# A change to a kernel

A Trainium2 kernel in raw Bass. Each change is traced through the code before it is run; then its result is given, and at the end why.

## The inputs

From the reference program:

~~~python
kernel_name = 'mk_seq_preln_d1_jaxref_r8_e30e4d'
~~~

The reference program's inputs, by name, type and shape:

~~~text
L0_attn_resid_stream: float32 [4, 1024, 128]
L0_attn_attn_mask: int32 [2, 256]
L0_attn_W_q: float32 [16, 128, 64]
L0_attn_W_k: float32 [16, 128, 64]
L0_attn_W_v: float32 [16, 128, 64]
L0_attn_W_o: float32 [16, 64, 128]
L0_attn_b_q: float32 [16, 64]
L0_attn_b_k: float32 [16, 64]
L0_attn_b_v: float32 [16, 64]
L0_attn_b_o: float32 [128]
L0_attn_ln_w: float32 [128]
L0_attn_ln_b: float32 [128]
L0_ffn_enc_W: float32 [128, 256]
L0_ffn_enc_b: float32 [256]
L0_ffn_s2c_W: float32 [256, 64]
L0_ffn_s2c_b: float32 [64]
L0_ffn_rW1: float32 [64, 64]
L0_ffn_rb1: float32 [64]
L0_ffn_rW2: float32 [64, 8]
L0_ffn_rb2: float32 [8]
L0_ffn_We1: float32 [8, 64, 128]
L0_ffn_be1: float32 [8, 128]
L0_ffn_We2: float32 [8, 128, 64]
L0_ffn_be2: float32 [8, 64]
L0_ffn_c2s_W: float32 [64, 256]
L0_ffn_c2s_b: float32 [256]
L0_ffn_dec_W: float32 [256, 128]
L0_ffn_dec_b: float32 [128]
L0_ffn_ln_g: float32 [128]
L0_ffn_ln_b: float32 [128]
~~~

## The kernel

This version passes the check below. Parts that the changes do not touch are left out, as marked.

~~~python
from contextlib import ExitStack
import numpy as np
import concourse.bass as bass
from concourse import mybir
F32 = mybir.dt.float32
F32R = mybir.dt.float32r
ACT = mybir.ActivationFunctionType
ALU = mybir.AluOpType
AXIS_X = mybir.AxisListType.X
P = 128
B, S, D = 4, 1024, 128
NH, DH = 16, 64
HP = NH // 2
STEPS = B * HP
QT = S // P
UNITS = 2 * QT
NT = B * S // P
CH = 512
NC = B * S // CH
TC = CH // P
HID, M, E = 256, 64, 8
HB = HID // P
LOW = 32
TR = 32
EPS = 1e-5
GSTEPS = 15
DMA = 16
# ... lines 28 to 30 left out
def build_program(nc, a, out):
    with ExitStack() as ctx:
        def sb(name, shape, dt=F32):
            return ctx.enter_context(nc.sbuf_tensor(name, shape, dt))
        def sem(name):
            return ctx.enter_context(nc.semaphore(name))
        X = sb("X", [P, NT, D])
        xt_dram = nc.dram_tensor("xt_scratch", (P, B * S), F32, kind="Internal").ap()
        v_dram = nc.dram_tensor("v_scratch", (2, P, S), F32, kind="Internal").ap()
# ... lines 40 to 45 left out
        BV = sb("BV", [P, NH * DH])
# ... lines 47 to 55 left out
        WQK, XTB = sb("WQK", [P, 2, P]), sb("XTB", [P, S])
        XW = sb("XW", [P, S])
        WF = sb("WF", [P, S + 2 * P], F32R)
        RAW = sb("RAW", [P, 4, CH])
        QS = sb("QS", [P, 2, S], F32R)
        KHP, KLP = (sb(name, [P, 2, 2, S], F32R) for name in ("KHP", "KLP"))
        KH, KL = ([x[:, i] for i in range(2)] for x in (KHP, KLP))
# ... lines 63 to 101 left out
        WE1_RAW = XTB[:, :].rearrange("p (e h) -> p e h", e=E)
        W2 = XW[:, 0:E * M].rearrange("p (e m) -> p e m", e=E)
        DECW = XW[:, 512:768].rearrange("p (m d) -> p m d", m=HB)
        C2SW = XW[:, 768:1024]
        wv = WV[:, :, :].rearrange("p h e -> p (h e)")
        ENCW = wv[:, 0:256]
        S2CW = wv[:, 256:512].rearrange("p (m c) -> p m c", m=HB)
        DECB = wv[:, 512:640]
        LNG = wv[:, 640:768]
        LNBB = wv[:, 768:896]
        RW1_RAW = wv[:, 896:1024]
        ENCB, S2CB, RB1 = BV[:, 0:2], BV[:, 2:3], BV[:, 3:4]
        RW2, RB2, BE1 = BV[:, 8:16], BV[:, 16:24], BV[:, 24:32]
        C2SB, BE2 = BV[:, 32:34], BV[:, 64:64 + E // 2]
        WE1 = WF[:, 0:S].rearrange("p (e h) -> p e h", e=E)
        RW1 = WF[:, S:S + P]
        HIGH = KL[0][:, 0, :]
        HIGH1 = KL[0][:, 1, 0:P]
        ONES = BV[:, 128:256]
        FST = BV[:, 256:256 + 6 * NT].rearrange("p (t c) -> p t c", c=6)
        FMV = BV[:, 448:448 + 2 * NT].rearrange("p (t c) -> p t c", c=2)
        FSD, FRS = BV[:, 512:512 + NT], BV[:, 544:544 + NT]
        CH_ = [KH[0][:, i, 0:CH] for i in range(2)]
        CL_ = [KH[0][:, i, CH:S] for i in range(2)]
        tiled = lambda f: f.rearrange("p (t d) -> p t d", d=P)
        YF, YT = tiled(RAW[:, 0, :]), RAW[:, 1, :]
# ... lines 128 to 140 left out
        NRM, PRO, OUT = tiled(SSB[0][:, 0:CH]), tiled(SSB[0][:, CH:S]), tiled(SSB[1][:, 0:CH])
        ST2, MV2, SD2, RS2 = (sb("ST2", [P, TC, 6]), sb("MV2", [P, TC, 2]), sb("SD2", [P, TC]), sb("RS2", [P, TC]))
        SP_ = [ctx.enter_context(nc.psum_tensor(f"SPS{i}", [P, S], F32)) for i in range(2)]
        ZB = ctx.enter_context(nc.psum_tensor("ZB", [P, P // TR, CH], F32))
        TB, Z, MB = [ZB[:, 0, :], ZB[:, 1, :]], ZB[:, 2, :], ZB[:, 3, :]
        NB = [(SP_[0][:, 0:CH], SP_[0][:, CH:S]), (SP_[1][:, 0:CH], SP_[1][:, CH:S])]
        NB = [NB[0], (TB[0], TB[1]), (Z, MB), (TB[0], TB[1])]
        QKB = [MB, Z, SP_[1][:, 0:CH], SP_[1][:, CH:S]]
        GB = [SP_[0][:, 0:CH], SP_[0][:, CH:S]]
        WB = [Z, GB[0], GB[1], Z]
        A0, A1 = SP_[1][:, 0:CH], SP_[1][:, CH:S]
# ... lines 152 to 172 left out
        pv_done = sem("pv_done"); z_copied = sem("z_copied"); zn_done = sem("zn_done")
        bias_filled = sem("bias_filled"); bias_ready = sem("bias_ready")
        rcp_done = sem("rcp_done"); rcp_turned = sem("rcp_turned")
# ... lines 176 to 182 stand in the diff
        f_turned = sem("f_turned"); f_yt = sem("f_yt"); f_enc = sem("f_enc"); f_et = sem("f_et")
        f_s2c = sem("f_s2c"); f_c32 = sem("f_c32"); f_cl = sem("f_cl")
# ... lines 185 to 192 left out
        def wait(eng, s, value):
            if not isinstance(value, int) or value > 0:
                eng.wait_ge(s, value)
        block = ctx.enter_context(nc.Block())
        def each_step(eng, body):
            body(0, 0, 0, True, False)
            with eng.Fori(0, STEPS // 2 - 1) as j:
# ... lines 200 to 206 stand in the diff
            with eng.Fori(0, NC // 2 - 1) as j:
                body(j * 2 + 1, 1, False, False)
                body(j * 2 + 2, 0, False, False)
            body(NC - 1, 1, False, True)
        def spread_count(it):
# ... lines 212 to 218 stand in the diff
                sp.wait_ge(v_filled, 3 + c)
            else:
                sp.wait_ge(qk_filled, it * 4)
                sp.nop(nofuse=True)
            sp.dma_start(XTB[:, c * CH:(c + 1) * CH], xt_dram[:, part]).then_inc(x_staged[c], DMA)
        def stage_xv(sp, it):
            sp.wait_ge(v_filled, it * 2)
            sp.nop(nofuse=True)
            sp.dma_start(XW[:, :], xt_dram[:, bass.ds(((it // HP) % B) * S, S)]).then_inc(xv_staged, DMA)
        def stage(sp, it):
            pair = it % HP
# ... lines 230 to 232 left out
            sp.dma_start(WQK[:, :, 0:DH], a["W_q"][bass.ds(pair * 2, 2), :, :].rearrange("h d e -> d h e")).then_inc(staged, DMA)
            sp.dma_start(WQK[:, :, DH:P], a["W_k"][bass.ds(pair * 2, 2), :, :].rearrange("h d e -> d h e")).then_inc(staged, DMA)
            if not (isinstance(it, int) and it == 0):
                sp.dma_start(BQKS[:, :], BQK[:, bass.ds(pair * 2, 2)]).then_inc(staged, DMA)
        def spread(sp, it, par, c):
            part = slice(c * CH, (c + 1) * CH)
# ... lines 239 to 244 left out
        def spread_v(sp, it, half, par, c):
            sp.wait_ge(v_stored[par], (half + 1) * DMA)
            sp.nop(nofuse=True)
            if not (isinstance(it, int) and it == 0):
                sp.wait_ge(pv_done, (it - 1) * QT + (c + 1) * TC)
            src = v_dram[par].rearrange("(j k) (t c) -> k j t c", k=TR, c=P)
            tiles = slice(c * TC, (c + 1) * TC)
            for i in range(P // TR):
                sp.dma_start(VR[i * TR:(i + 1) * TR, :, tiles, :], src[:, :, tiles, :]).then_inc((v_early, v_late)[c], DMA)
        def spread_sums(sp, it):
# ... lines 255 to 258 left out
            if isinstance(it, int) and it == STEPS - 1:
# ... lines 260 to 262 left out
            for h in range(2):
                sp.dma_start(RSB[h * DH:(h + 1) * DH, :, :], rcp_dram[h].rearrange("g r c -> g (r c)").partition_broadcast(DH)).then_inc(r_spread, DMA)
        @block.sync
        def _(sp):
            x_tiles = a["x"].rearrange("b (t p) d -> p (b t) d", p=P)
            def load_x(b):
                sp.dma_start(X[:, b * QT:(b + 1) * QT, :], x_tiles[:, b * QT:(b + 1) * QT, :]).then_inc(x_loaded[b], DMA)
# ... lines 270 to 272 left out
            sp.dma_start(BQK[0:DH, :], a["b_q"].rearrange("h e -> e h"), allow_slow_non_contiguous=True).then_inc(bqk_loaded, DMA)
            sp.dma_start(BQK[DH:P, :], a["b_k"].rearrange("h e -> e h"), allow_slow_non_contiguous=True).then_inc(bqk_loaded, DMA)
# ... lines 275 to 280 left out
            sp.dma_start(BO[:, :], a["b_o"].partition_broadcast(P)).then_inc(wo_loaded, DMA)
            sp.dma_start(BVT[:, :], a["b_v"].rearrange("(p h) e -> (h e) p", h=2), allow_slow_non_contiguous=True).then_inc(wo_loaded, DMA)
            def store_xt(b):
                sp.wait_ge(xt_ready, 2 * b + 2)
                sp.dma_start(xt_dram[:, b * S:(b + 1) * S], XST[b]).then_inc(xt_stored[b], DMA)
# ... lines 286 to 290 left out
            def body(it, half, par, first, last):
                nhalf = half + 1 if par else half
# ... lines 293 to 304 stand in the diff
                        store_xt(1)
                        sp.wait_ge(xt_stored[0], DMA)
# ... lines 307 to 309 left out
                        stage_x(sp, it + 2, 1)
                spread_v(sp, it, half, par, 0)
# ... lines 312 to 317 stand in the diff
                if first:
                    store_xt(2)
# ... lines 320 to 352 stand in the diff
            def store(c):
                sp.wait_ge(f_out, c + 1)
                sp.nop(nofuse=True)
                sp.dma_start(out_tiles[:, bass.ds(c * TC, TC), :], OUT).then_inc(stored, DMA)
            def spread_gates(c, par):
# ... lines 358 to 362 left out
                for h in range(2):
                    sp.dma_start(GATES[par][h * M:(h + 1) * M],
                                 gate_dram[par].rearrange("(p h) n -> h p n", h=2)[h].partition_broadcast(M)).then_inc(f_spread, DMA)
            sp.wait_ge(pv_done, STEPS * QT)
# ... lines 367 to 378 left out
        def split_q(gp, it, s):
            h, c = s % 2, s // 2
            part = slice(c * CH, (c + 1) * CH)
# ... lines 382 to 388 left out
            gp.tensor_tensor(QS[DH:P, h, part], q, high.bitcast(F32), ALU.subtract).then_inc(q_split, 1)
        def split_k(gp, it, par, s):
            h, c = s % 2, s // 2
            part = slice(c * CH, (c + 1) * CH)
# ... lines 393 to 397 left out
            gp.tensor_tensor(KL[par][DH:P, h, part], k, high.bitcast(F32), ALU.subtract).then_inc(k_split, 1)
        def divide(gp, it, g):
            gp.wait_ge(z_copied, it * 2 + 2)
# ... lines 401 to 403 left out
            gp.tensor_tensor(z, z, RSB[:, g, :].rearrange("p (i t r) -> p i t r", t=TC, r=TR), ALU.mult).then_inc(zn_done, 1)
        def add_out(gp, it, g):
            gp.wait_ge(out_copied, it * 2 + g + 1)
            xs = X[:, bass.ds((it // HP) * QT + g * TC, TC), :]
            gp.tensor_tensor(xs, xs, OT[:, :].rearrange("p (t d) -> p t d", d=D), ALU.add).then_inc(out_evac, 1)
        @block.gpsimd
        def _(gp):
# ... lines 411 to 415 left out
            gp.affine_select(out=MASK[:, S - P:S], in_=MASK[:, S - P:S], compare_op=ALU.is_ge, fill=BIG,
                             base=0, pattern=[[-1, P]], channel_multiplier=1).then_inc(pool_const, 1)
            gp.memset(OT[:, :], 0.0).then_inc(out_evac, 1)
# ... lines 419 to 424 left out
            gp.tensor_scalar(BQK[:, :], BQK[:, :], QKSCALE[:, 0:1], None, ALU.mult).then_inc(pool_const, 1)
# ... lines 426 to 435 left out
            t = slice((B - 1) * QT, B * QT)
            gp.tensor_tensor(NY[B - 1], X[:, t, :], NMV[:, t, 0:1].broadcast_to([P, QT, D]), ALU.subtract).then_inc(ln_centred, 1)
# ... lines 438 to 444 stand in the diff
                    for s in range(4):
                        if first and s == 2:
# ... lines 447 to 451 left out
                if not first:
# ... lines 453 to 455 left out
                    gp.wait_ge(out_evac, it * 2)
# ... lines 457 to 460 left out
                if not first:
                    add_out(gp, it - 1, 1)
                    gp.wait_ge(out_evac, it * 2 + 1)
                if first:
                    gp.wait_ge(bias_ready, 1)
                    for b in range(B):
# ... lines 467 to 469 left out
                            gp.wait_ge(ln_y3, 1)
                        gp.tensor_tensor(X[:, b * QT:(b + 1) * QT, :], X[:, b * QT:(b + 1) * QT, :],
# ... lines 472 to 483 stand in the diff
                gp.wait_ge(nrm_free, c + 2)
                gp.wait_ge(stored, (c + 1) * DMA)
                gp.nop(nofuse=True)
# ... lines 487 to 495 stand in the diff
            add_out(gp, STEPS - 1, 1)
# ... lines 497 to 502 stand in the diff
                    wait(gp, f_pairs, c * 2 + i - 1)
                    gp.nop(nofuse=True)
                    gp.tensor_tensor(OG[0], OG[0], OG[i], ALU.add).then_inc(f_pairs, 1)
                gp.wait_ge(f_og, c * 4 + 4)
                gp.wait_ge(f_pairs, c * 2 + 2)
                gp.nop(nofuse=True)
                gp.tensor_tensor(O, OG[0], OG[3], ALU.add).then_inc(f_o, 1)
# ... lines 510 to 518 stand in the diff
            finish(NC - 1)
        def turn_norm(pe, b):
# ... lines 521 to 528 left out
        def side(x, it):
            if isinstance(it, int):
                return x[:, it % 2]
            if len(x.shape) == 4:
                return x[:, bass.ds(it % 2, 1)].rearrange("p o a b -> p (o a) b")
            return x[:, bass.ds(it % 2, 1)].rearrange("p o a -> p (o a)")
        def pe_qk(pe, it, s, bank):
            h, c = s % 2, s // 2
            pe.matmul(bank, WQK[:, h, :], XTB[:, c * CH:(c + 1) * CH], start=True, stop=True).then_inc(qk_filled, 1)
        def pe_v(pe, it, s, bank):
            xt = XTB if isinstance(it, int) and it < 2 else XW
            for k in range(TC):
                t = s * TC + k
                last = pe.matmul(bank[:, k * P:(k + 1) * P], xt[:, t * P:(t + 1) * P],
                                 WV[:, bass.ds((it % HP) * 2, 2), :].rearrange("p h e -> p (h e)"), start=True, stop=True)
# ... lines 544 to 553 left out
        def pe_values(pe, it, *blocks):
            for kt in blocks:
# ... lines 556 to 560 left out
                for j in range(P // TR):
                    for i in range(P // TR):
                        rows = slice(i * TR, (i + 1) * TR)
                        for h in range(2):
                            last = pe.matmul(ZB[h * DH:(h + 1) * DH, i, kt * TR:QT * TR], VR[rows, j, kt, h * DH:(h + 1) * DH],
                                             turned_block(h, kt, j, rows), start=(kt == 0 and j == 0),
                                             stop=(kt == QT - 1 and j == P // TR - 1))
                last.then_inc(pv_done, 1)
        def pe_out(pe, it, g, bank):
            pe.wait_ge(zn_done, it * 2 + g + 1)
            for i in range(TC):
                last = pe.matmul(bank[:, i * P:(i + 1) * P], ZN[g][:, i * P:(i + 1) * P],
                                 WO[:, bass.ds(it % HP, 1), :].rearrange("p o d -> p (o d)"), start=True, stop=True)
            last.then_inc(out_filled, 1)
# ... lines 575 to 580 left out
        def pe_step(pe, it, first, last):
            def scores(*units):
                for n in units:
# ... lines 584 to 587 left out
                    wait(pe, s_masked, it * UNITS + n - 1)
                    pe_scores(pe, it, n)
            def qk(s):
# ... lines 591 to 597 left out
                if s == 2:
                    if not first:
                        pe.wait_ge(x_staged[1], it * DMA)
                    wait(pe, out_copied, it * 2 - 2)
# ... lines 602 to 604 left out
            def v_of(s):
# ... lines 606 to 609 left out
                else:
                    pe.wait_ge(z_copied, it * 2 - 1)
# ... lines 612 to 614 left out
            def values(*blocks):
                if first:
                    return
                if blocks[0] == 0:
                    if last:
                        pe.wait_ge(out_copied, it * 2 - 2)
# ... lines 621 to 668 left out
        def pe_norm_turn(pe, k):
            pe.wait_ge(f_y, k + 1)
            wait(pe, f_t1, k)
            for i in range(TC):
                last = pe.transpose(A0[:, i * P:(i + 1) * P], YF[:, i, :], IDENT[:, :])
            last.then_inc(f_turned, 1)
        def pe_encode(pe, c):
            pe.wait_ge(f_yt, c + 1)
            wait(pe, gate_step, c * GSTEPS - GSTEPS + 1)
            for m, bank in ((0, A1), (1, A0)):
                pe.matmul(bank, ENCW[:, m * P:(m + 1) * P], YT, start=True, stop=True).then_inc(f_enc, 1)
        def pe_cont(pe, c):
            pe.wait_ge(f_et, c * 2 + 2)
            for m in range(HB):
                last = pe.matmul(A1, S2CW[:, m, :], ET[m], start=(m == 0), stop=(m == HB - 1))
            last.then_inc(f_s2c, 1)
        def pe_router(pe, c, par):
            pe.wait_ge(f_cl, c + 1)
            pe.matmul(A0, RW1, CH_[par], start=True, stop=False)
            pe.matmul(A0, RW1, CL_[par], start=False, stop=True).then_inc(f_r1, 1)
        def pe_logits(pe, c):
            pe.wait_ge(f_t1, c + 1)
            for k in range(TC):
                last = pe.matmul(A1[:, k * E:(k + 1) * E], T1[:, k * P:(k + 1) * P], RW2, start=True, stop=True)
            last.then_inc(f_lg, 1)
        def pe_hidden(pe, c, par, e):
            wait(pe, f_relu, c * E + e - 1)
            pe.matmul(TB[e % 2][:, :], WE1[:, e, :], CH_[par], start=True, stop=False)
            pe.matmul(TB[e % 2][:, :], WE1[:, e, :], CL_[par], start=False, stop=True).then_inc(f_h, 1)
        def pe_experts(pe, c, p):
            pe.wait_ge(f_relu, c * E + 2 * p + 2)
            wait(pe, f_og, c * 4 + (0, -2, -1, 1)[p])
            for h in range(2):
                last = pe.matmul(WB[p][h * M:(h + 1) * M, :], W2[:, 2 * p + h, :], H[(2 * p + h) % 4], start=True, stop=True)
            last.then_inc(f_w2, 1)
        def pe_c2s(pe, c, m, bank=MB):
            if m == 0:
                pe.wait_ge(f_o, c + 1)
            elif bank is MB:
                pe.wait_ge(f_smt, c * 2 + 1)
            pe.matmul(bank[:, :], C2SW[:, m * P:(m + 1) * P], O, start=True, stop=True).then_inc(f_c2s, 1)
        def pe_decode(pe, c):
            pe.wait_ge(f_smt, c * 2 + 2)
            for k in range(TC):
                for m in range(HB):
                    last = pe.matmul(MB[:, k * P:(k + 1) * P], SMT[m][:, k * P:(k + 1) * P], DECW[:, m, :], start=(m == 0), stop=(m == HB - 1))
            last.then_inc(f_dec, 1)
        @block.tensor
        def _(pe):
# ... lines 718 to 728 left out
            with pe.Fori(0, STEPS - 2) as j:
                pe_step(pe, j + 1, False, False)
# ... lines 731 to 762 stand in the diff
                    pe_c2s(pe, c - 1, 0)
                pe_hidden(pe, c, par, 4)
                if not last:
                    pe_cont(pe, c + 1)
# ... lines 767 to 770 left out
                if not last:
                    pe_router(pe, c + 1, 1 - par)
# ... lines 773 to 775 left out
                if not last:
                    pe_logits(pe, c + 1)
# ... lines 778 to 786 left out
        def dve_turn(v, it, n, after=False):
            v.wait_ge(exp_done, it * UNITS + n + 1)
            if n % 2 == 0 and after:
                v.wait_ge(pv_done, (it - 1) * QT + n // 2 + 1)
# ... lines 791 to 795 left out
            v.wait_ge(rcp_done, it + 2)
            v.transpose(RT[:, :, :].rearrange("p g c -> p (g c)"), RCP[:, :, :].rearrange("p g c -> p (g c)")).then_inc(rcp_turned, 1)
# ... lines 798 to 812 stand in the diff
            v.tensor_tensor(S2CB, S2CB, GB[0][:, D:D + 1], ALU.add).then_inc(f_biases, 1)
        def f_norm_stats(v, tiles):
            for t in tiles:
                v.bn_stats(FST[:, t, :], X[:, t, :]).then_inc(f_stats, 1)
            for t in tiles:
                v.wait_ge(f_stats, t + 1)
                v.bn_aggr(FMV[:, t, :], FST[:, t, :]).then_inc(f_aggr, 1)
        def f_norm_scale(v, i):
            v.wait_ge(f_sd, i + 1)
            v.reciprocal(FRS[:, FNORM[i]], FSD[:, FNORM[i]]).then_inc(f_rs, 1)
        def dve_mask(v, it, par, n):
            w = (n // 2 + 1) * P
            v.wait_ge(s_filled, it * UNITS + n + 1)
            wait(v, exp_done, it * UNITS + n - 1)
            v.nop(nofuse=True)
            v.tensor_tensor_reduce(out=SSB[n % 2][:, 0:w], in0=SP_[n % 2][:, 0:w], in1=MASK[:, S - w:S], scale=1.0, scalar=BIG,
                                   op0=ALU.add, op1=ALU.min, accum_out=NM[:, par * UNITS + n:par * UNITS + n + 1]).then_inc(s_masked, 1)
        def norm_stats(v, b):
            v.wait_ge(x_loaded[b], DMA)
            for k in range(b * QT, (b + 1) * QT):
                v.bn_stats(NST[:, k, :], X[:, k, :]).then_inc(ln_stats, 1)
            for k in range(b * QT, (b + 1) * QT):
                v.wait_ge(ln_stats, k + 1)
                v.bn_aggr(NMV[:, k, :], NST[:, k, :]).then_inc(ln_aggr, 1)
        def norm_scale(v, i, t):
# ... lines 838 to 842 left out
            step(v.tensor_tensor(NVAR[:, t], NMV[:, t, 1], NRS[:, t], ALU.mult), 2)
            v.tensor_tensor(NVAR[:, t], NVAR[:, t], NRS[:, t], ALU.mult).then_inc(ln_step, 1)
            v.wait_ge(ln_sd, 2 * i + 3)
            step(v.reciprocal(NRS2[:, t], NSD2[:, t]), 4)
            step(v.tensor_tensor(NSCALE[:, t], NRS[:, t], NRS2[:, t], ALU.mult), 5)
        def norm_apply(v, b):
            for k in range(QT):
                t = b * QT + k
                op = v.tensor_scalar(NY[b][:, k, :], X[:, t, :], NMV[:, t, 0:1], NSCALE[:, t:t + 1], ALU.subtract, ALU.mult)
                if k % TC == TC - 1:
                    op.then_inc(ln_y, 1)
        def norm_late(v, b):
            t = slice(b * QT, (b + 1) * QT)
            v.tensor_tensor(NY[b], X[:, t, :], NMV[:, t, 0:1].broadcast_to([P, QT, D]), ALU.subtract).then_inc(ln_shifted, 1)
            v.wait_ge(ln_shifted, b)
            v.tensor_tensor(NY[b], NY[b], NSCALE[:, t].unsqueeze(2).broadcast_to([P, QT, D]), ALU.mult).then_inc(ln_y, 2)
        def dve_step(v, it, half, par, first, last):
# ... lines 860 to 862 left out
                for n in units:
                    dve_turn(v, it, n, not first)
# ... lines 865 to 886 stand in the diff
            mask(2)
            turn_back(15)
            back()
            mask(3)
# ... lines 891 to 932 stand in the diff
            v.tensor_tensor(LG, per(A1[:, 0:TC * E]), RB2.unsqueeze(1).broadcast_to([P, TC, E]), ALU.add).then_inc(gate_step, 1)
            v.wait_ge(gate_step, s + 1)
            v.tensor_reduce(MX, LG, AXIS_X, ALU.max).then_inc(gate_step, 1)
            v.wait_ge(gate_step, s + 2)
            v.tensor_tensor(LM, LG, MX.unsqueeze(2).broadcast_to([P, TC, E]), ALU.subtract).then_inc(gate_step, 1)
        def gates_2(v, c, beside):
            s = c * GSTEPS + 3
            over = lambda x: x.unsqueeze(2).broadcast_to([P, TC, E])
            first = PB.unsqueeze(3).broadcast_to([P, TC, E, E])
            other = PB.unsqueeze(2).broadcast_to([P, TC, E, E])
# ... lines 943 to 950 left out
            step(v.tensor_tensor(PB, EX, over(RSUM), ALU.mult), 3)
            step(v.tensor_tensor(EQ, other, first, ALU.is_equal), 4)
            step(v.tensor_tensor(EQ, EQ, LOWER[:, :, :].unsqueeze(1).broadcast_to([P, TC, E, E]), ALU.mult), 5)
# ... lines 954 to 956 left out
            step(v.scalar_tensor_tensor(G1, RK, 1.5, PB, ALU.is_lt, ALU.mult), 9)
            step(v.tensor_reduce(GS, G1, AXIS_X, ALU.add), 10)
            step(v.reciprocal(RG, GS), 11)
            step(v.tensor_tensor(GE.rearrange("p (e t) -> p t e", t=TC), G1, over(RG), ALU.mult), 12)
            wait(v, f_written, c * DMA)
            v.transpose(GT, GE).then_inc(f_gt, 1)
        def dve_low(v, c, par):
            v.wait_ge(f_c32, c * 2 + 2)
            v.tensor_tensor(CL_[par], C32, CH_[par].bitcast(F32), ALU.subtract).then_inc(f_cl, 1)
        def dve_gate(v, c, par, p):
            v.wait_ge(f_w2, c * 4 + p + 1)
            if p == 0:
                v.wait_ge(f_spread, c * (2 * DMA) + 2 * DMA)
                wait(v, f_o, c)
            v.nop(nofuse=True)
            v.scalar_tensor_tensor(OG[p], WB[p], BE2[:, p:p + 1], GATES[par][:, p, :], ALU.add, ALU.mult).then_inc(f_og, 1)
        def dve_decoded(v, c):
            v.wait_ge(f_dec, c + 1)
            v.tensor_tensor(DD, tiled(MB[:, :]), DECB.unsqueeze(1).broadcast_to([P, TC, D]), ALU.add).then_inc(f_d, 1)
# ... lines 976 to 983 left out
        def dve_out_norm(v, c):
# ... lines 985 to 988 left out
            for k in range(TC):
                last = v.tensor_scalar(NRM[:, k, :], DT[:, k, :], MV2[:, k, 0:1], RS2[:, k:k + 1], ALU.subtract, ALU.mult)
            last.then_inc(g_y, 1)
        @block.vector
        def _(v):
# ... lines 994 to 1002 left out
            for s in range(2):
# ... lines 1004 to 1007 left out
                v.tensor_tensor(KL[0][DH:P, s, 0:CH], k, high.bitcast(F32), ALU.subtract).then_inc(k_split, 1)
# ... lines 1009 to 1017 left out
            it = STEPS - 1
            for n in range(UNITS - 3, UNITS):
# ... lines 1020 to 1049 stand in the diff
            dve_out_stats(v, NC - 1)
            dve_out_norm(v, NC - 1)
        def norm_out(act, b):
# ... lines 1053 to 1056 left out
        def act_qk(act, it, s, bias, bank):
            h, c = s % 2, s // 2
            act.wait_ge(qk_filled, it * 4 + s + 1)
            if not (isinstance(it, int) and it == 0):
                act.wait_ge(q_split, (it - 1) * 4 + s + 1)
                act.wait_ge(k_split, (it - 1) * 4 + s + 1)
# ... lines 1063 to 1069 stand in the diff
            else:
                act.activation(stack[0:M], raw[0:M], ACT.Copy).then_inc(f_high, 1)
        def f_deviations(act, i):
            act.wait_ge(f_aggr, FNORM[i].stop)
            act.activation(FSD[:, FNORM[i]], FMV[:, FNORM[i], 1], ACT.Sqrt, bias=EPST[:, 0:1]).then_inc(f_sd, 1)
        def act_exp(act, it, par, n):
            w = (n // 2 + 1) * P
            col = par * UNITS + n
            act.wait_ge(s_masked, it * UNITS + n + 1)
            wait(act, turned, it * UNITS + (n + 1 - RING if n >= UNITS // 2 + RING else n + 1 + RING - UNITS if n >= UNITS // 2 else n + 1 - UNITS))
            act.activation(exps_of(n), SSB[n % 2][:, 0:w], ACT.Exp, bias=NM[:, col:col + 1], scale=-1.0,
                           accum_out=L[:, col:col + 1]).then_inc(exp_done, 1)
# ... lines 1082 to 1084 left out
        def act_z(act, it, k):
            banks = slice(2 - k * 2, 4 - k * 2)
            act.wait_ge(pv_done, it * QT + QT)
            act.activation(PTZ[:, QT * 9 * P:QT * 9 * P + 2 * CH].rearrange("p (q i r) -> p i q r", i=P // TR, r=TR)[:, banks],
                           ZB[:, banks, 0:QT * TR].rearrange("p i (q r) -> p i q r", r=TR), ACT.Copy).then_inc(z_copied, 1)
        def act_out(act, it, g, bank):
            act.wait_ge(out_filled, it * 2 + g + 1)
            act.wait_ge(out_evac, it * 2 + g + 1)
            act.activation(OT[:, :], bank, ACT.Copy).then_inc(out_copied, 1)
        def act_step(act, it, half, par, first, last):
            def exps_to(n0, n1):
                for n in range(n0, n1):
                    act_exp(act, it, par, n)
# ... lines 1098 to 1100 left out
            def out_of(g):
                if not first:
                    act_out(act, it - 1, g, TB[g])
# ... lines 1104 to 1108 left out
            if first:
                exps_to(0, 1)
                qk(0)
                qk(1)
                exps_to(1, 2)
                qk(2)
                qk(3)
                exps_to(2, 7)
            else:
                qk(0)
                exps_to(0, 1)
                qk(1)
                qk(2)
                qk(3)
# ... lines 1123 to 1153 stand in the diff
            out_of(1)
        @block.scalar
        def _(act):
# ... lines 1157 to 1175 left out
            def turn_of(k):
                act.wait_ge(f_turned, k + 1)
                act.activation(YT, A0, ACT.Copy).then_inc(f_yt, 1)
            def encoded(c):
                for m, bank in ((0, A1), (1, A0)):
                    act.wait_ge(f_enc, c * 2 + m + 1)
                    act.activation(ET[m], bank, ACT.Tanh, bias=ENCB[:, m:m + 1], scale=0.5).then_inc(f_et, 1)
            def cont(c, par):
                act.wait_ge(f_s2c, c + 1)
                wait(act, f_cl, c)
                act.activation(C32, A1, ACT.Identity, bias=S2CB).then_inc(f_c32, 1)
                act.activation(CH_[par], A1, ACT.Identity, bias=S2CB).then_inc(f_c32, 1)
            def routed(c):
                act.wait_ge(f_r1, c + 1)
                act.activation(T1, A0, ACT.Tanh, bias=RB1).then_inc(f_t1, 1)
            def exps(c):
                act.wait_ge(gate_step, c * GSTEPS + 3)
                act.activation(EX, LM, ACT.Exp).then_inc(f_ex, 1)
            def hidden(c, e):
                act.wait_ge(f_h, c * E + e + 1)
                wait(act, f_w2, c * 4 + e // 2 - 1)
                act.activation(H[e % 4], TB[e % 2][:, :], ACT.Relu, bias=BE1[:, e:e + 1]).then_inc(f_relu, 1)
            def out_hidden(c, m, bank=MB):
                act.wait_ge(f_c2s, c * 2 + m + 1)
                act.activation(SMT[m], bank[:, :], ACT.Tanh, bias=C2SB[:, m:m + 1], scale=0.5).then_inc(f_smt, 1)
            def decoded(c):
                act.wait_ge(f_d, c + 1)
                act.activation(DT, DD, ACT.Tanh, scale=0.5).then_inc(f_dt, 1)
# ... lines 1204 to 1229 stand in the diff
                hidden(c, 4)
                if not last:
                    cont(c + 1, 1 - par)
# ... lines 1233 to 1240 left out
                if not last:
                    exps(c + 1)
# ... lines 1243 to 1249 stand in the diff
            out_hidden(NC - 1, 1, A0)
            decoded(NC - 1)
            out_deviation(NC - 1)
_NAMES = {
    "x": "L0_attn_resid_stream", "W_q": "L0_attn_W_q", "W_k": "L0_attn_W_k", "W_v": "L0_attn_W_v", "W_o": "L0_attn_W_o",
    "b_q": "L0_attn_b_q", "b_k": "L0_attn_b_k", "b_v": "L0_attn_b_v", "b_o": "L0_attn_b_o", "ln_w": "L0_attn_ln_w",
    "ln_b": "L0_attn_ln_b", "enc_W": "L0_ffn_enc_W", "enc_b": "L0_ffn_enc_b", "s2c_W": "L0_ffn_s2c_W", "s2c_b": "L0_ffn_s2c_b",
    "rW1": "L0_ffn_rW1", "rb1": "L0_ffn_rb1", "rW2": "L0_ffn_rW2", "rb2": "L0_ffn_rb2", "We1": "L0_ffn_We1", "be1": "L0_ffn_be1",
    "We2": "L0_ffn_We2", "be2": "L0_ffn_be2", "c2s_W": "L0_ffn_c2s_W", "c2s_b": "L0_ffn_c2s_b", "dec_W": "L0_ffn_dec_W",
    "dec_b": "L0_ffn_dec_b", "ln_g": "L0_ffn_ln_g", "ln_b2": "L0_ffn_ln_b",
}
def kernel(**inputs):
# ... lines 1262 to 1269 left out
    out = nc.dram_tensor("out_x", (B, S, D), F32, kind="ExternalOutput").ap()
# ... lines 1271 to 1273 left out
~~~

## The check

Each version is built for the chip and then run in the instruction-level simulator with its race detector on. The run must end, and the outputs must be finite and agree with the reference within bounds. A version can fail by a data race, a semaphore race, a deadlock, NaN or inf, wrong values, a read of memory that it has not written, or a refusal by the build. The simulator fills memory that was never written with NaN and refuses most reads of bytes that still belong to an earlier tile.

## Change 1, to the kernel above

~~~diff
--- before.py
+++ after.py
@@ -176,7 +176,7 @@
         r_written = sem("r_written")
         r_spread = sem("r_spread")
         out_filled = sem("out_filled"); out_copied = sem("out_copied"); out_evac = sem("out_evac")
-        f_loaded = sem("f_loaded"); f_high = sem("f_high"); f_weights = sem("f_weights"); zeroed = sem("zeroed")
+        f_loaded = sem("f_loaded"); f_late = sem("f_late"); f_high = sem("f_high"); f_weights = sem("f_weights"); zeroed = sem("zeroed")
         f_sums = sem("f_sums"); f_biases = sem("f_biases")
         f_stats = sem("f_stats"); f_aggr = sem("f_aggr"); f_sd = sem("f_sd"); f_rs = sem("f_rs")
         f_centred = sem("f_centred"); f_y = sem("f_y")
@@ -200,7 +200,7 @@
                 body(j * 2 + 1, j, 1, False, False)
                 body(j * 2 + 2, j + 1, 0, False, False)
             body(STEPS - 1, STEPS // 2 - 1, 1, False, True)
-        FNORM = (slice(0, NT - QT), slice(NT - QT, NT))
+        FNORM = (slice(0, QT), slice(QT, NT - QT), slice(NT - QT, NT))
         NORM_TILES = (slice(0, QT), slice(QT, NT))
         def each_chunk(eng, body):
             body(0, 0, True, False)
@@ -212,7 +212,7 @@
             return (it + 1) * (SPREADS * DMA)
         def staged_count(it):
             return it * (3 * DMA) + 2 * DMA
-        FFN_LOADS = 27
+        FFN_LOADS, FFN_LATE = 15, 12
         def stage_x(sp, it, c):
             part = bass.ds(((it // HP) % B) * S + c * CH, CH)
             if isinstance(it, int) and it == 2:
@@ -293,12 +293,12 @@
                 if first:
                     store_v(sp, 0, 0)
                 else:
-                    if not last:
+                    if last:
+                        load_router()
+                    else:
                         stage_xv(sp, it + 1)
                     spread_sums(sp, it - 1)
-                if last:
-                    load_ffn()
-                else:
+                if not last:
                     stage(sp, it + 2)
                     spread(sp, it + 1, 1 - par, 0)
                     if first:
@@ -312,6 +312,8 @@
                 if first:
                     stage_x(sp, it + 2, 0)
                     stage_x(sp, it + 2, 1)
+                if last:
+                    load_experts()
                 spread_v(sp, it, half, par, 1)
                 if not last:
                     store_v(sp, it + 1, 1 - par)
@@ -320,33 +322,38 @@
                     store_xt(3)
                     for b in range(1, B):
                         sp.wait_ge(xt_stored[b], DMA)
-            def load_ffn():
+            col = lambda x: x.rearrange("(o p) -> p o", o=1)
+            def load_router():
                 sp.wait_ge(v_filled, STEPS * 2)
                 sp.wait_ge(staged, staged_count(STEPS))
+                sp.wait_ge(zeroed, 2)
+                loads = [(ENCW, a["enc_W"]), (ENCB, a["enc_b"].rearrange("(m p) -> p m", p=P)),
+                         (S2CW[:, :, 0:M], a["s2c_W"].rearrange("(m p) c -> p m c", p=P)),
+                         (S2CW[:, :, M:P], a["s2c_W"].rearrange("(m p) c -> p m c", p=P)),
+                         (DECW, a["dec_W"].rearrange("(m p) d -> p m d", p=P)),
+                         (C2SB, a["c2s_b"].rearrange("(m p) -> p m", p=P)),
+                         (S2CB[0:M], col(a["s2c_b"])), (S2CB[M:P], col(a["s2c_b"])),
+                         (DECB, a["dec_b"].partition_broadcast(P)),
+                         (RW1_RAW[0:M, 0:M], a["rW1"]), (RW1_RAW[M:P, 0:M], a["rW1"]),
+                         (RW1_RAW[0:M, M:P], a["rW1"]), (RW1_RAW[M:P, M:P], a["rW1"]),
+                         (RB1[0:M], col(a["rb1"])), (RB1[M:P], col(a["rb1"]))]
+                for dst, src in loads:
+                    sp.dma_start(dst, src, allow_slow_non_contiguous=True).then_inc(f_loaded, DMA)
+                assert len(loads) == FFN_LOADS
+            def load_experts():
                 for c in range(2):
                     sp.wait_ge(x_staged[c], (STEPS - 1) * DMA)
-                sp.wait_ge(zeroed, 1)
-                col = lambda x: x.rearrange("(o p) -> p o", o=1)
-                n = 0
-                for dst, src in [(WE1_RAW[r], a["We1"].rearrange("e m h -> m e h")) for r in (slice(0, M), slice(M, P))] + \
-                        [(W2, a["We2"].rearrange("e h m -> h e m")), (DECW, a["dec_W"].rearrange("(m p) d -> p m d", p=P)),
-                         (C2SW[0:M], a["c2s_W"]), (C2SW[M:P], a["c2s_W"]), (ENCW, a["enc_W"]),
-                         (S2CW[:, :, 0:M], a["s2c_W"].rearrange("(m p) c -> p m c", p=P)),
-                         (S2CW[:, :, M:P], a["s2c_W"].rearrange("(m p) c -> p m c", p=P)),
-                         (DECB, a["dec_b"].partition_broadcast(P)), (LNG, a["ln_g"].partition_broadcast(P)),
-                         (LNBB, a["ln_b2"].partition_broadcast(P)),
-                         (RW1_RAW[0:M, 0:M], a["rW1"]), (RW1_RAW[M:P, 0:M], a["rW1"]),
-                         (RW1_RAW[0:M, M:P], a["rW1"]), (RW1_RAW[M:P, M:P], a["rW1"]),
-                         (S2CB[0:M], col(a["s2c_b"])), (S2CB[M:P], col(a["s2c_b"])),
-                         (RB1[0:M], col(a["rb1"])), (RB1[M:P], col(a["rb1"])),
-                         (RW2[0:M], a["rW2"]), (RB2, a["rb2"].partition_broadcast(P)),
-                         (ENCB, a["enc_b"].rearrange("(m p) -> p m", p=P)), (C2SB, a["c2s_b"].rearrange("(m p) -> p m", p=P)),
+                loads = [(WE1_RAW[r], a["We1"].rearrange("e m h -> m e h")) for r in (slice(0, M), slice(M, P))] + \
+                        [(RW2[0:M], a["rW2"]), (RB2, a["rb2"].partition_broadcast(P)),
                          (BE1, a["be1"].rearrange("e h -> h e")),
+                         (W2, a["We2"].rearrange("e h m -> h e m")),
+                         (C2SW[0:M], a["c2s_W"]), (C2SW[M:P], a["c2s_W"]),
                          (BE2[0:M], a["be2"].rearrange("(p h) m -> h m p", h=2)[0]),
-                         (BE2[M:P], a["be2"].rearrange("(p h) m -> h m p", h=2)[1])]:
-                    sp.dma_start(dst, src, allow_slow_non_contiguous=True).then_inc(f_loaded, DMA)
-                    n += 1
-                assert n == FFN_LOADS
+                         (BE2[M:P], a["be2"].rearrange("(p h) m -> h m p", h=2)[1]),
+                         (LNG, a["ln_g"].partition_broadcast(P)), (LNBB, a["ln_b2"].partition_broadcast(P))]
+                for dst, src in loads:
+                    sp.dma_start(dst, src, allow_slow_non_contiguous=True).then_inc(f_late, DMA)
+                assert len(loads) == FFN_LATE
             each_step(sp, body)
             spread_sums(sp, STEPS - 1)
             out_tiles = out.rearrange("b (t p) d -> p (b t) d", p=P)
@@ -438,7 +445,24 @@
             gp.wait_ge(ln_centred, 1)
             gp.tensor_tensor(NY[B - 1], NY[B - 1], NSCALE[:, t].unsqueeze(2).broadcast_to([P, QT, D]), ALU.mult).then_inc(ln_y3, 1)
             gp.wait_ge(ln_y3, 1)
+            def norm_in(c, k):
+                wait(gp, f_turned, k)
+                gp.tensor_tensor(YF, X[:, bass.ds(c * TC, TC), :],
+                                 FMV[:, bass.ds(c * TC, TC), 0:1].broadcast_to([P, TC, D]), ALU.subtract).then_inc(f_centred, 1)
+                gp.wait_ge(f_centred, k + 1)
+                gp.tensor_tensor(YF, YF, FRS[:, bass.ds(c * TC, TC)].unsqueeze(2).broadcast_to([P, TC, D]), ALU.mult).then_inc(f_y, 1)
+            def low_halves():
+                gp.wait_ge(f_high, 2)
+                gp.tensor_tensor(RW1[M:P], RW1_RAW[M:P], HIGH1[M:P].bitcast(F32), ALU.subtract).then_inc(f_weights, 1)
+                gp.wait_ge(f_high, 4)
+                gp.tensor_tensor(WF[M:P, 0:S], XTB[M:P, :], HIGH[M:P].bitcast(F32), ALU.subtract).then_inc(f_weights, 1)
             def body(it, half, par, first, last):
+                if last:
+                    gp.wait_ge(f_loaded, FFN_LOADS * DMA)
+                    for w in (ENCB, C2SB, S2CW, DECW):
+                        gp.tensor_scalar(w, w, 0.5, None, ALU.mult).then_inc(f_weights, 1)
+                    gp.wait_ge(f_rs, 1)
+                    norm_in(0, 0)
                 if not last:
                     if not first:
                         gp.wait_ge(s_filled, it * UNITS)
@@ -472,12 +496,6 @@
                                          BO[:, :].unsqueeze(1).broadcast_to([P, QT, D]), ALU.add).then_inc(bo_added, 1)
                     gp.wait_ge(bo_added, B)
             each_step(gp, body)
-            def norm_in(c, k):
-                wait(gp, f_turned, k)
-                gp.tensor_tensor(YF, X[:, bass.ds(c * TC, TC), :],
-                                 FMV[:, bass.ds(c * TC, TC), 0:1].broadcast_to([P, TC, D]), ALU.subtract).then_inc(f_centred, 1)
-                gp.wait_ge(f_centred, k + 1)
-                gp.tensor_tensor(YF, YF, FRS[:, bass.ds(c * TC, TC)].unsqueeze(2).broadcast_to([P, TC, D]), ALU.mult).then_inc(f_y, 1)
             def finish(c):
                 gp.wait_ge(g_y, c + 1)
                 gp.tensor_tensor(PRO, NRM, LNG.unsqueeze(1).broadcast_to([P, TC, D]), ALU.mult).then_inc(nrm_free, 1)
@@ -487,9 +505,10 @@
                 gp.tensor_tensor(OUT, PRO, LNBB.unsqueeze(1).broadcast_to([P, TC, D]), ALU.add).then_inc(f_shifted, 1)
                 gp.wait_ge(f_shifted, c + 1)
                 gp.tensor_tensor(OUT, OUT, X[:, bass.ds(c * TC, TC), :], ALU.add).then_inc(f_out, 1)
-            gp.wait_ge(f_rs, 1)
-            norm_in(0, 0)
             norm_in(1, 1)
+            gp.wait_ge(f_y, 2)
+            low_halves()
+            gp.wait_ge(f_weights, 6)
             divide(gp, STEPS - 1, 0)
             divide(gp, STEPS - 1, 1)
             add_out(gp, STEPS - 1, 0)
@@ -497,6 +516,7 @@
             gp.wait_ge(exp_done, STEPS * UNITS)
             gp.memset(PRO[:, 0, 0:1], 0.0).then_inc(nrm_free, 1)
             gp.memset(OUT[:, 0, 0:1], 0.0).then_inc(stored, DMA)
+            gp.wait_ge(f_rs, 2)
             def sum_pairs(c):
                 for i in (1, 2):
                     gp.wait_ge(f_og, c * 4 + i + 1)
@@ -510,9 +530,9 @@
             def chunk(c, par, first, last):
                 if not last:
                     norm_in((c + 2) % NC, c + 2)
+                sum_pairs(c)
                 if first:
-                    gp.wait_ge(f_rs, 2)
-                sum_pairs(c)
+                    gp.wait_ge(f_rs, 3)
                 if not first:
                     finish(c - 1)
             each_chunk(gp, chunk)
@@ -731,32 +751,38 @@
             pe_step(pe, STEPS - 1, False, True)
             it = STEPS - 1
             pe.wait_ge(s_masked, STEPS * UNITS)
-            pe.wait_ge(f_weights, 6)
+            pe.wait_ge(zeroed, 2)
+            pe.wait_ge(f_weights, 4)
             pe.matmul(GB[0][:, 0:D], ONES, DECW[:, 0, :], start=True, stop=False)
             pe.matmul(GB[0][:, 0:D], ONES, DECW[:, 1, :], start=False, stop=True)
             pe.matmul(GB[0][:, D:D + 8], S2CW[:, 0, :], ONES[:, 0:8], start=True, stop=False)
             pe.matmul(GB[0][:, D:D + 8], S2CW[:, 1, :], ONES[:, 0:8], start=False, stop=True).then_inc(f_sums, 1)
             pe_norm_turn(pe, 0)
+            pe_encode(pe, 0)
             pe.wait_ge(out_copied, STEPS * 2 - 2)
             pe_values(pe, it, 0, 1)
-            pe_encode(pe, 0)
+            pe_cont(pe, 0)
             pe_values(pe, it, 2, 3)
-            pe_cont(pe, 0)
+            pe.wait_ge(f_weights, 5)
+            pe_router(pe, 0, 0)
             pe_values(pe, it, 4, 5)
-            pe_router(pe, 0, 0)
+            pe.wait_ge(f_late, FFN_LATE * DMA)
+            pe_logits(pe, 0)
             pe_values(pe, it, 6, 7)
-            pe_logits(pe, 0)
             pe_norm_turn(pe, 1)
-            pe_out(pe, it, 0, Z)
-            pe_out(pe, it, 1, MB)
             pe.wait_ge(f_biases, 2)
-            pe.wait_ge(out_copied, STEPS * 2)
+            pe.wait_ge(f_weights, 6)
+            pe.wait_ge(z_copied, STEPS * 2)
             def chunk(c, par, first, last):
                 pe_hidden(pe, c, par, 0)
                 pe_hidden(pe, c, par, 1)
                 if not last:
                     pe_encode(pe, c + 1)
                 pe_hidden(pe, c, par, 2)
+                if first:
+                    pe_out(pe, STEPS - 1, 0, Z)
+                    pe_out(pe, STEPS - 1, 1, MB)
+                    pe.wait_ge(out_copied, STEPS * 2)
                 pe_experts(pe, c, 0)
                 pe_hidden(pe, c, par, 3)
                 if not first:
@@ -798,15 +824,6 @@
         def dve_bias(v):
             v.wait_ge(bias_filled, 1)
             v.tensor_tensor(BO[:, :], BO[:, :], TB[0][:, 0:D], ALU.add).then_inc(bias_ready, 1)
-        def dve_prepare(v, n):
-            if n == 0:
-                v.wait_ge(f_high, 2)
-                v.tensor_tensor(WF[M:P, 0:S], XTB[M:P, :], HIGH[M:P].bitcast(F32), ALU.subtract).then_inc(f_weights, 1)
-            if n == 1:
-                v.wait_ge(f_high, 4)
-                v.tensor_tensor(RW1[M:P], RW1_RAW[M:P], HIGH1[M:P].bitcast(F32), ALU.subtract).then_inc(f_weights, 1)
-                for w in (ENCB, C2SB, S2CW, DECW):
-                    v.tensor_scalar(w, w, 0.5, None, ALU.mult).then_inc(f_weights, 1)
         def dve_biases(v):
             v.wait_ge(f_sums, 1)
             v.tensor_tensor(DECB, DECB, GB[0][:, 0:D], ALU.add).then_inc(f_biases, 1)
@@ -865,22 +882,17 @@
             def turn_back(n):
                 if not first:
                     dve_turn(v, it - 1, n)
-            def stats(n):
-                if last:
-                    if n == 1:
-                        v.wait_ge(out_evac, (STEPS - HP) * 2 + 1)
-                    f_norm_stats(v, range(3 * n - 3, 3 * n))
             def back():
                 if not first:
                     dve_reciprocal(v, it - 1, 1 - par)
+            if last:
+                v.memset(BV[:, 0:P], 0.0).then_inc(zeroed, 1)
+                v.memset(ONES, 1.0).then_inc(zeroed, 1)
             turn_back(13)
             mask(0)
             if first:
                 mask(1)
                 norm_late(v, 1)
-            if last:
-                v.memset(BV[:, 0:P], 0.0).then_inc(zeroed, 1)
-                v.memset(ONES, 1.0).then_inc(zeroed, 1)
             turn_back(14)
             if not first:
                 mask(1)
@@ -891,42 +903,34 @@
             mask(4)
             if first:
                 norm_late(v, 2)
-            stats(1)
+            if last:
+                v.wait_ge(out_evac, (STEPS - HP) * 2 + 1)
+                f_norm_stats(v, range(0, QT))
             if first:
                 mask(5)
             turn(0, 1)
             if not first:
                 mask(5)
             mask(6)
-            stats(2)
             turn(2, 3)
-            stats(3)
             mask(7)
             mask(8)
             turn(4, 5)
-            stats(4)
+            if last:
+                f_norm_scale(v, 0)
             mask(9)
             mask(10)
             turn(6, 7, 8)
-            stats(5)
             mask(11)
             mask(12)
-            stats(6)
             if first:
                 dve_bias(v)
             turn(9)
-            stats(7)
             mask(13)
             turn(10, 11)
-            stats(8)
             mask(14)
-            if last:
-                dve_prepare(v, 0)
             mask(15)
             turn(12)
-            if last:
-                dve_prepare(v, 1)
-                f_norm_scale(v, 0)
         def gates_1(v, c):
             v.wait_ge(f_lg, c + 1)
             s = c * GSTEPS
@@ -1020,30 +1024,32 @@
                 dve_turn(v, it, n)
             dve_reciprocal(v, it, 1)
             dve_biases(v)
-            v.wait_ge(zeroed, 2)
+            f_norm_stats(v, range(QT, NT - QT))
             dve_low(v, 0, 0)
             gates_1(v, 0)
             gates_2(v, 0, {})
+            f_norm_scale(v, 1)
             def chunk(c, par, first, last):
+                if not last:
+                    dve_low(v, c + 1, 1 - par)
+                dve_gate(v, c, par, 0)
+                dve_gate(v, c, par, 1)
+                if not first:
+                    dve_decoded(v, c - 1)
+                if not last:
+                    gates_1(v, c + 1)
+                dve_gate(v, c, par, 2)
                 if first:
                     v.wait_ge(out_evac, STEPS * 2 + 1)
                     f_norm_stats(v, range(NT - QT, NT))
-                    f_norm_scale(v, 1)
-                if not last:
-                    dve_low(v, c + 1, 1 - par)
-                dve_gate(v, c, par, 0)
-                dve_gate(v, c, par, 1)
-                if not first:
-                    dve_decoded(v, c - 1)
-                if not last:
-                    gates_1(v, c + 1)
-                dve_gate(v, c, par, 2)
-                if not first:
+                else:
                     dve_out_stats(v, c - 1)
                 if not last:
                     gates_2(v, c + 1, {})
                 dve_gate(v, c, par, 3)
-                if not first:
+                if first:
+                    f_norm_scale(v, 2)
+                else:
                     dve_out_norm(v, c - 1)
             each_chunk(v, chunk)
             dve_decoded(v, NC - 1)
@@ -1063,7 +1069,6 @@
                 act.nop(nofuse=True)
             act.activation(RAW[:, s, :], bank, ACT.Identity, bias=bias[:, h:h + 1], scale=QKSCALE[:, 0:1]).then_inc(qk_evac, 1)
         def weight_halves(act, r):
-            act.wait_ge(f_loaded, FFN_LOADS * DMA)
             raw, high, stack = ((XTB[:, :], HIGH, WF[:, 0:S]), (RW1_RAW, HIGH1, RW1))[r // 2]
             if r % 2 == 0:
                 act.activation(high, raw, ACT.Copy).then_inc(f_high, 1)
@@ -1123,31 +1128,22 @@
                 exps_to(1, 7)
             if first:
                 norm_out(act, 1)
+            if last:
+                f_deviations(act, 0)
             exps_to(7, 9)
             if first:
                 norm_out(act, 2)
-            if last:
-                weight_halves(act, 0)
-            exps_to(9, 10)
-            if last:
-                weight_halves(act, 1)
-            exps_to(10, 11)
+            exps_to(9, 11)
             if first:
                 norm_out(act, 3)
-            if last:
-                weight_halves(act, 2)
             exps_to(11, 12)
             if not first:
                 act_z(act, it - 1, 0)
                 act_z(act, it - 1, 1)
             exps_to(12, 13)
             v_of(0)
-            if last:
-                weight_halves(act, 3)
             exps_to(13, 14)
             v_of(1)
-            if last:
-                f_deviations(act, 0)
             exps_to(14, 15)
             out_of(0)
             exps_to(15, 16)
@@ -1204,26 +1200,31 @@
             def out_deviation(c):
                 act.wait_ge(g_aggr, (c + 1) * TC)
                 act.activation(SD2[:, :], MV2[:, :, 1], ACT.Sqrt, bias=EPS4[:, 0:1]).then_inc(g_sd, 1)
-            act.wait_ge(f_weights, 6)
+            act.wait_ge(f_weights, 4)
             turn_of(0)
             encoded(0)
+            weight_halves(act, 2)
+            weight_halves(act, 3)
+            act.wait_ge(f_late, FFN_LATE * DMA)
+            weight_halves(act, 0)
+            weight_halves(act, 1)
             act.wait_ge(f_biases, 2)
             cont(0, 0)
             routed(0)
-            turn_of(1)
+            f_deviations(act, 1)
+            exps(0)
             act_z(act, STEPS - 1, 0)
             act_z(act, STEPS - 1, 1)
-            act_out(act, STEPS - 1, 0, Z)
-            act_out(act, STEPS - 1, 1, MB)
-            exps(0)
+            turn_of(1)
             def chunk(c, par, first, last):
                 hidden(c, 0)
                 hidden(c, 1)
-                if first:
-                    f_deviations(act, 1)
                 if not last:
                     encoded(c + 1)
                 hidden(c, 2)
+                if first:
+                    act_out(act, STEPS - 1, 0, Z)
+                    act_out(act, STEPS - 1, 1, MB)
                 hidden(c, 3)
                 if not first:
                     out_hidden(c - 1, 0)
@@ -1243,7 +1244,9 @@
                 hidden(c, 7)
                 if not last:
                     turn_of(c + 2)
-                if not first:
+                if first:
+                    f_deviations(act, 2)
+                else:
                     out_deviation(c - 1)
             each_chunk(act, chunk)
             out_hidden(NC - 1, 0)
~~~

### Trace

1. Hunks, in the diff's order.
   - New semaphore `f_late`; `FNORM` becomes three slices; `FFN_LOADS, FFN_LATE = 15, 12`.
   - SP: `load_router()` runs before `spread_sums`, and `load_experts()` after the first `spread_v`. They write WV, XW, BV and XTB.
   - Pool: halving of four weights and `norm_in(0, 0)` (RAW row 0) at the head of the last body, `low_halves`, and changed `f_rs` waits.
   - PE: waits on `zeroed` and `f_weights` 4/5/6 and on `f_late`, an interleave moved one slot earlier, and `pe_out` inside chunk 0 (Z, MB).
   - DVE: memsets moved to the start of the last step, statistics regrouped, `dve_prepare` and the `zeroed` wait removed.
   - ACT: `weight_halves` moved after the step, without its `f_loaded` wait; deviations, `exps`, `act_z` and `act_out` moved.

2. Counts. The router list is ENCW, ENCB, two S2CW, DECW, C2SB, two S2CB, DECB, four RW1_RAW and two RB1 = 15. The expert list is 2 WE1_RAW, RW2, RB2, BE1, W2, 2 C2SW, 2 BE2, LNG and LNBB = 12. Together they make the old 27. Both waits use full totals (240 and 192), so no partial DMA count is trusted.

3. Can the router loads hit live bytes? `v_filled >= STEPS * 2` is 64, so every V matmul has finished with WV and XW, which hold ENCW to RW1_RAW and DECW. BV needs both memsets first: `sp.wait_ge(zeroed, 2)`. `load_experts` follows on the same queue and inherits those waits. XTB needs the last projection done: `stage_x` for step 32 waits `qk_filled` 128, and `x_staged[c] >= 31*16` covers the stagings for steps 2 to 32. All destinations close.

4. Does SP block ahead of `spread_sums(30)`? `zeroed` comes from DVE before `turn_back(13)` in step 31. DVE arrives there from step 30, whose `spread_v` and `spread` were issued in earlier SP bodies. No cycle.

5. Does Pool block at the head of its last body? It waits for `f_rs` 1, which DVE signals after `turn(4, 5)`. That needs `f_sd` 1 from ACT after exp 6, which needs `f_aggr` 8 from DVE after `mask(4)`. `mask(5)` and `mask(6)` come after the statistics, so ACT's exps 5 and 6 are supplied. Pool's delayed work for step 30 starts with `divide`, which needs `z_copied`; ACT makes that only after exp 11. Units 0 to 8 therefore do not visibly need it. The statistics wait is `out_evac >= 49`: one memset plus 48 additions for steps 0 to 23, so batches 0 to 2 are final.

6. Is RAW row 0 free for `norm_in(0, 0)`? Its last readers are Pool's own splits for step 31. `f_rs` 1 lies behind last-step masks and scores, which consume those splits. `norm_in(1, 1)` waits `f_turned` 1, so PE has read the first YF.

7. Weights. Pool waits 240 on `f_loaded`, halves four tensors and raises `f_weights` to 4. PE and ACT wait 4, which also orders them behind the router loads and so replaces ACT's removed wait. ACT runs halves 2 and 3 (RW1, `f_high` 2), then waits `f_late`, then runs 0 and 1 (`f_high` 4). `low_halves` follows that order: RW1 gives 5, WF gives 6. The router waits 5; `pe_hidden` waits 6. RW2's zero rows come from the memset behind `zeroed` 2, and its DMA is covered by PE's `f_late` wait. BE1 on ACT is behind `f_late`; BE2 on DVE is behind PE's through `f_w2`; LNG on Pool is behind `f_high` 4. DVE's removed `zeroed` wait leaves RB2 ordered by `f_lg`. HIGH and HIGH1 sit in KL[0], parity 0, while step 31 uses parity 1.

8. PSUM before the chunks. `pe_norm_turn(0)` writes A0 after `s_masked` 512. `pe_encode(0)` writes A1, then A0 after `f_yt` 1. `pe_cont` waits `f_et` 2, the router waits `f_cl` 1, logits wait `f_t1` 1, and `pe_norm_turn(1)` waits `f_y` 2 and `f_t1` 1. `pe_encode(1)` waits `f_yt` 2 and `gate_step` 1, after the logits in A1 are read. Each reuse has its wait.

9. ZB now carries `pe_hidden` while step 31 is unfinished. Is that a bank conflict? `pe.wait_ge(z_copied, STEPS * 2)` is 64, two per step, so both ACT copies have read all four banks. Hidden units use banks 0 and 1, `pe_out` uses Z and MB, and `out_copied` 64 precedes `pe_experts(0)`, which reuses Z. The Trainium skill's PSUM page makes same-bank, same-quadrant access by two engines a collision; these waits separate it.

10. Deadlock in chunk 0? PE does hidden 0, hidden 1, encode 1, hidden 2, out 0, out 1; ACT does the matching sequence. `encode(1)` needs `norm_in(1, 1)`, issued before Pool's divides. `act_out(31, 0)` needs `out_evac` 63 = 1 + 62, and the second needs 64 from Pool's `add_out(31, 0)`. Pool's `f_weights` 6 wait is met by itself through `f_high` 4. All run.

11. `f_rs`. Chunks 0 and 1 use tiles 0 to 7 (value 1), chunks 2 to 5 tiles 8 to 23 (value 2), chunks 6 and 7 tiles 24 to 31 (value 3). Pool waits 2 before chunk 0 and 3 inside it; `norm_in` for chunk 6 is issued at trip 4. Value 2: DVE statistics reach 24, ACT `f_deviations(1)` precedes `exps(0)`, and DVE scales after `gates_2(0)`. Value 3: DVE waits `out_evac` 65 after Pool's last addition, and ACT deviates after `turn_of(2)`, fed by `norm_in(2, 2)`. Pool waits 3 only after `sum_pairs(0)`, and DVE issues gate 3 before `f_norm_scale(2)`. No cycle.

12. Aliases. Logits now precede values 6 and 7, so LG, EX and PB may be written while `pe_values` still reads VR and turned blocks. H[0..2] may be written before `pe_out` reads ZN, and OG may be written before `add_out(31, 1)` reads OT. The definitions of these views are left out (lines 128 to 140), so an overlap can be neither shown nor excluded. GATES has its own guard, `sp.wait_ge(pv_done, STEPS * QT)`.

13. Forecast: no printed line gives a fault. The riskiest new access is `pe_hidden` into ZB before `pe_out`, closed by the `z_copied` 64 wait. The remaining risk is a hidden alias, which would show as a data race.

Verdict before the run: it passes the check (chance of passing: 70 in 100).

### Result

The version passed the check. It also gave the right result on a Trainium2 chip.

## Why change 1 passed

A near version failed with a data race:

~~~text
RaceCondition: Serialization hazard (Pool instruction with Q7 core 4 reading SBUF partitions 64-79 then Pool instruction with Q7 core 0 reading SBUF partitions 64-79): the earlier instruction is Pool instruction #659 and engine Pool is only synchronized with Pool instructions through #658 when the current instruction issues; two Q7 cores both reading, or both writing, the same 16 SBUF partitions at the same time can corrupt data and hang the Pool engine (seen on trn2 hardware). Make the Pool engine wait for the earlier instruction's completion before it issues the current one.
Earlier instruction:
[cut]
~~~

From that version to this one:

~~~diff
--- before.py
+++ after.py
@@ -507,5 +507,7 @@
                 gp.tensor_tensor(OUT, OUT, X[:, bass.ds(c * TC, TC), :], ALU.add).then_inc(f_out, 1)
             norm_in(1, 1)
+            gp.wait_ge(f_y, 2)
             low_halves()
+            gp.wait_ge(f_weights, 6)
             divide(gp, STEPS - 1, 0)
             divide(gp, STEPS - 1, 1)
~~~

The place where it could most easily have broken is on the Pool queue. `norm_in` works on all 128 partitions, so Q7 core 4 handles partitions 64-79. `low_halves` works on `RW1[M:P]` and `WF[M:P, 0:S]`, which start at partition 64, and cores are counted from that start, so core 0 handles the same 64-79. Moving these subtractions from DVE to Pool created that pairing.

The Trainium skill's GPSIMD page says consecutive Pool instructions are no barrier between the cores. The message gives the sharper rule: two cores both reading, or both writing, the same 16 partitions must be separated by a completion wait. `gp.wait_ge(f_high, 2)` comes from ACT and does not wait for the second operation of `norm_in(1, 1)`.

The near version lacked both added lines. Its message, core 4 then core 0, with Pool synchronized only through #658, likely names that second operation as #659, since `gp.wait_ge(f_centred, k + 1)` already covers the first. `gp.wait_ge(f_y, 2)` closes it. The reverse order, core 0 in `low_halves` then core 4 in `divide`, is closed by `gp.wait_ge(f_weights, 6)`; removing only that line was not run. The two subtractions in `low_halves` share one start, so their cores agree.

The trace in hindsight. The forecast was right, but for an incomplete reason: the Q7 core hazard is never examined. Step 7 treats `f_weights` 5 and 6 only as counts for PE, and step 10 only asks whether Pool's own wait can be met. Neither says what `gp.wait_ge(f_y, 2)` protects, and step 13 names the `z_copied` 64 wait as the riskiest spot instead.

One clause in step 3 overstates: the loads into BV touch only columns 0 to 67, which the first memset clears, so they need only `zeroed` 1, as the version before waited; no conclusion depends on it. Step 12 left possible overlaps of LG, EX, PB, H and OG with earlier buffers open, because lines 128 to 140 are left out; the race detector reported none in this run. Step 6 on the splits of step 31 also leans partly on left-out lines.

To carry over. When work on a partition sub-range moves to Pool, compare the start partition of each operand with its Pool neighbours before and after, and check that a completion wait stands between instructions whose Q7 cores map differently onto the same 16 partitions.
